# A change to a kernel

A Trainium2 kernel in raw Bass. Each change is traced through the code before it is run; then its result is given, and at the end why.

## The kernel

This version passes the check below. Parts that the changes do not touch are left out, as marked.

~~~python
from contextlib import ExitStack
import concourse.bass as bass
from concourse import mybir
F32 = mybir.dt.float32
F32R = mybir.dt.float32r
ALU = mybir.AluOpType
ACT = mybir.ActivationFunctionType
AX_X = mybir.AxisListType.X
P = 128
EPS = 1e-5
REPLACED = -3.0e38
FFN_SCALING = 32.0 / 16
class Tile:
    def __init__(self, number, rounds=None):
        self.number, self.rounds = number, rounds
    def __add__(self, k):
        return Tile(self.number + k, self.rounds)
    @property
    def parity(self):
        return self.number % 2
# ... lines 21 to 29 stand in the diff
def after_apart(engine, semaphore, value):
    after(engine, semaphore, value)
    engine.nop(nofuse=True)
def flamingo_block(nc, x, ctx, g_xattn, g_ffn, Wq, Wk, Wv, Wskip, A, B, Wr, out):
    batches, C, N = x.shape
    M = ctx.shape[2]
    K, RANK, D = A.shape
    TILES = batches * C // P
    NCH = N // P
    DCH = D // P
    KR = K * RANK
# ... lines 41 to 48 stand in the diff
    out_t = out.rearrange("(t b) c n -> t (b c) n", b=2)
# ... lines 50 to 52 left out
    with ExitStack() as stack:
        def sb(name, shape, dt=F32):
            return stack.enter_context(nc.sbuf_tensor(name, shape, dt))
        def bank(name):
            return stack.enter_context(nc.psum_tensor(name, [P, 512], F32))
        def sem(name):
            return stack.enter_context(nc.semaphore(name))
# ... lines 60 to 63 left out
        wr = sb("wr", [K, D])
        a_raw = sb("a_raw", [P, KCH, D])
        b_raw = sb("b_raw", [P, DCH, P * RANK])
# ... lines 67 to 79 stand in the diff
        xt = [sb(f"xt{u}", [P, N]) for u in range(2)]
        ct = [sb(f"ct{u}", [P, M]) for u in range(2)]
        xn = sb("xn", [P, N])
        xn_hi = [sb(f"xn_hi{u}", [P, N], F32R) for u in range(2)]
        xn_lo = [sb(f"xn_lo{u}", [P, N], F32R) for u in range(2)]
# ... lines 85 to 95 left out
        prob_n = sb("prob_n", [P, 2, 4, M])
# ... lines 97 to 108 stand in the diff
        top16 = sb("top16", [P, 2 * TOP])
        minus_top = sb("minus_top", [P, 1])
        gate_exp = sb("gate_exp", [P, K])
# ... lines 112 to 128 stand in the diff
        vs_in = sem("vs_in")
        wr_in = sem("wr_in")
        a_in = sem("a_in")
# ... lines 132 to 150 stand in the diff
        b_lo_made = sem("b_lo_made")
        g_made = sem("g_made")
        v_made = sem("v_made")
# ... lines 154 to 162 stand in the diff
        xn_hi_made = sem("xn_hi_made")
        exp_made = sem("exp_made")
        pt_hi_made = sem("pt_hi_made")
# ... lines 166 to 171 stand in the diff
        v_lo_made = sem("v_lo_made")
        max_made = sem("max_made")
        rec_made = sem("rec_made")
        pt_lo_made = sem("pt_lo_made")
# ... lines 176 to 183 stand in the diff
        rstd1_step = sem("rstd1_step")
# ... lines 185 to 198 stand in the diff
        A_GROUPS = 2 * DCH
        b_view = b_raw[:].rearrange("p c (d j r) -> p c j d r", j=KCH, r=RPC)
        def a_group(g):
            return g % DCH, g // DCH
        block = stack.enter_context(nc.Block())
        @block.sync
        def _(sp):
# ... lines 206 to 210 left out
            sp.dma_start(xt[0][:], x_t[0]).then_inc(x_in[0], 16)
            sp.dma_start(wq[:], Wq).then_inc(qk_in, 16)
            sp.dma_start(wk2[:], Wk.unsqueeze(1).to_broadcast([C, 2, C])).then_inc(qk_in, 16)
            sp.dma_start(wv2[:], Wv.unsqueeze(1).to_broadcast([C, 2, C])).then_inc(vs_in, 16)
            sp.dma_start(ct[0][:], ctx_t[0]).then_inc(ctx_in[0], 16)
            sp.dma_start(ws2[:], Wskip.unsqueeze(1).to_broadcast([C, 2, C])).then_inc(vs_in, 16)
            sp.dma_start(wr[:], Wr).then_inc(wr_in, 16)
            sp.dma_start(xt[1][:], x_t[1]).then_inc(x_in[1], 16)
            sp.dma_start(ct[1][:], ctx_t[1]).then_inc(ctx_in[1], 16)
            for r in range(RPC):
                sp.dma_start(a_raw[r * K:(r + 1) * K, :, :], A_v[r]).then_inc(a_in, 16)
            load_b(0)
# ... lines 223 to 242 stand in the diff
            nc.gpsimd.memset(minus_half[:], -0.5).then_inc(const_made, 1)
            pool.wait_ge(const_made, 1)
            nc.gpsimd.affine_select(out=ident[:], in_=ident[:], compare_op=ALU.not_equal, fill=1.0, base=0,
                                    pattern=[[-1, P]], channel_multiplier=1).then_inc(const_made, 1)
            def split_b(c):
                pool.wait_ge(b_hi_made, c + 1)
                nc.gpsimd.tensor_tensor(b_lo[:, :, c * P:(c + 1) * P], b_view[:, c, :, :, 0],
                                        b_hi[:, :, c * P:(c + 1) * P].bitcast(F32), ALU.subtract).then_inc(b_lo_made, 1)
            def inverse_deviation(p):
                after_apart(pool, ln1_step, p.count(2, 2))
                nc.gpsimd.tensor_scalar(rstd1[:, 1:2], mean_var1[:, 1:2], EPS, None, ALU.add).then_inc(rstd1_step, 1)
                after(pool, rstd1_step, p.count(2, 1))
                nc.gpsimd.tensor_tensor(rstd1[:, 0:1], rstd1[:, 1:2], minus_half[:], ALU.pow).then_inc(rstd1_step, 1)
            def split_xn(p):
                after(pool, xn_hi_made, p.count(1, 1))
                nc.gpsimd.tensor_tensor(xn_lo[p.parity][:], xn[:], xn_hi[p.parity][:].bitcast(F32), ALU.subtract).then_inc(xn_lo_made, 1)
# ... lines 259 to 286 stand in the diff
            for n, g in enumerate((g_xattn, g_ffn)):
                act.dma_start(gates_in[:, n:n + 1], g.rearrange("(a n) -> a n", a=1).to_broadcast([P, 1])).then_inc(g_in, 16)
            act.wait_ge(g_in, 32)
            nc.scalar.activation(tanh_g[:], gates_in[:], ACT.Tanh).then_inc(tanh_made, 1)
# ... lines 291 to 297 stand in the diff
                act.wait_ge(b_in[c], 16 * RPC)
                nc.scalar.activation(b_hi[:, :, c * P:(c + 1) * P], b_view[:, c, :, :, 0], ACT.Copy).then_inc(b_hi_made, 1)
            def split_xn(p):
                after(act, xn_made, p.count(1, 1))
                nc.scalar.activation(xn_hi[p.parity][:], xn[:], ACT.Copy).then_inc(xn_hi_made, 1)
            def split_g(p, bank):
                after(act, g_made, p.count(1, 1))
                for b in range(2):
                    g = nc.scalar.activation(g_hi[p.parity][b * C:(b + 1) * C, b, :], bank[b * C:(b + 1) * C, 0:M], ACT.Copy)
                g.then_inc(g_hi_made, 1)
            def split_v(p, bank):
                after(act, v_made, p.count(1, 1))
                nc.scalar.activation(v_hi[p.parity][:].rearrange(v_blocks, c=C)[:, ::3, :],
# ... lines 311 to 324 stand in the diff
                    for q in range(4):
# ... lines 326 to 348 stand in the diff
                    split_a(range(6, A_GROUPS))
                if prep:
# ... lines 351 to 377 stand in the diff
            for u in range(2):
# ... lines 379 to 384 left out
            nc.vector.memset(ws_bd[:], 0.0).then_inc(zeroed, 1)
# ... lines 386 to 392 stand in the diff
            def split_g(p, bank):
                for b in range(2):
                    own = slice(b * C, (b + 1) * C)
                    g = nc.vector.tensor_tensor(g_lo[p.parity][own, b, :], bank[own, 0:M], g_hi[p.parity][own, b, :].bitcast(F32), ALU.subtract)
                g.then_inc(g_lo_made, 1)
            def split_v(p, bank):
                nc.vector.tensor_tensor(v_lo[p.parity][:].rearrange(v_blocks, c=C)[:, ::3, :], bank[:, P:2 * P].rearrange(v_blocks, c=C),
                                        v_hi[p.parity][:].bitcast(F32).rearrange(v_blocks, c=C)[:, ::3, :], ALU.subtract).then_inc(v_lo_made, 1)
            def statistics(p):
                after(dve, x_in[p.parity], p.dma_count(1))
                nc.vector.bn_stats(stats1[:], xt[p.parity][:]).then_inc(ln1_step, 1)
                after_apart(dve, ln1_step, p.count(2, 1))
                nc.vector.bn_aggr(mean_var1[:], stats1[:]).then_inc(ln1_step, 1)
            def normalize(p):
                after(dve, rstd1_step, p.count(2, 2))
                after(dve, ln1_step, p.count(2, 2))
                after(dve, xn_lo_made, p.count(1))
                nc.vector.tensor_scalar(xn[:], xt[p.parity][:], mean_var1[:, 0:1], rstd1[:, 0:1], ALU.subtract, ALU.mult).then_inc(xn_made, 1)
            statistics(Tile(0))
            dve.wait_ge(zeroed, 11)
            dve.wait_ge(qk_t, 1)
            for b in range(2):
                own = slice(b * C, (b + 1) * C)
# ... lines 416 to 425 stand in the diff
                nc.vector.tensor_scalar(wv_bd[own, own], ps_e[1][own, 0:C], tanh_g[own, 0:1], None, ALU.mult).then_inc(wv_ready, 1)
            for b in range(2):
                own = slice(b * C, (b + 1) * C)
                nc.vector.tensor_scalar(ws_bd[own, own], ps_e[1][own, C:2 * C], tanh_g[own, 0:1], None, ALU.mult).then_inc(ws_ready, 1)
            statistics(Tile(1))
# ... lines 431 to 436 left out
            nc.vector.tensor_tensor(ws_lo[:], ws_bd[:], ws_hi[:].bitcast(F32), ALU.subtract).then_inc(ws_ready, 1)
# ... lines 438 to 464 stand in the diff
                                            axis=AX_X, op=ALU.max, negate=True).then_inc(max_made, 1)
                def reciprocals(s):
                    after(dve, exp_made, i.count(2, s + 1))
                    nc.vector.reciprocal(prob_rec[:, s, :], prob_sum[:, s, :]).then_inc(rec_made, 1)
                def pt_half(s):
                    after(dve, pt_hi_made, i.count(2, s + 1))
# ... lines 471 to 535 stand in the diff
                    nc.vector.match_replace(scores_less8[:], top16[:, 0:TOP], scores[:], REPLACED).then_inc(top_step, 1)
                    after_apart(dve, top_step, f.count(9, 3))
                    nc.vector.max(top16[:, TOP:2 * TOP], scores_less8[:]).then_inc(top_step, 1)
# ... lines 539 to 544 stand in the diff
                                                   accum_out=gate_sum[:]).then_inc(top_step, 1)
# ... lines 546 to 564 stand in the diff
            pe.wait_ge(const_made, 3)
# ... lines 566 to 570 left out
            nc.tensor.transpose(ps_e[1][:, C:2 * C], ws2[:].rearrange(flat), ident[0:C, 0:C]).then_inc(vs_t, 1)
            def a_transposes(groups):
                pe.wait_ge(a_in, 16 * RPC)
                for g in groups:
                    if g >= 3:
                        pe.wait_ge(a_lo_made, g - 2)
                    c, half = a_group(g)
# ... lines 578 to 581 left out
            def g_product(p, bank):
                after(pe, ctx_in[p.parity], p.dma_count(1))
                nc.tensor.matmul(bank[:, 0:M], qk_bd[:], ct[p.parity][:], start=True, stop=True).then_inc(g_made, 1)
# ... lines 585 to 598 stand in the diff
            def split_product(dst, hi_l, lo_l, hi_r, lo_r, start, stop):
# ... lines 600 to 608 stand in the diff
                        n = (2 * s + q) * P
                        w = split_product(ps_e[s][:, q * 2 * M:(q + 1) * 2 * M],
# ... lines 611 to 614 left out
                def prob_transposes(s):
                    after(pe, norm_made, i.count(2, s + 1))
                    after(pe, pt_lo_made, i.count(2, s))
                    for q in range(2):
# ... lines 619 to 702 stand in the diff
                    for b in range(2):
                        half = slice(b * P, (b + 1) * P)
                        w = split_product(ps_yx[:], v_hi[u][:, half], v_lo[u][:, half], pt_hi[:, b], pt_lo[:, b], False, b == 1)
# ... lines 706 to 717 stand in the diff
def kernel(**inputs):
# ... lines 719 to 731 left out
~~~

## The check

Each version is built for the chip and then run in the instruction-level simulator with its race detector on. The run must end, and the outputs must be finite and agree with the reference within bounds. A version can fail by a data race, a semaphore race, a deadlock, NaN or inf, wrong values, a read of memory that it has not written, or a refusal by the build. The simulator fills memory that was never written with NaN and refuses most reads of bytes that still belong to an earlier tile.

## Change 1, to the kernel above

~~~diff
--- before.py
+++ after.py
@@ -21,9 +21,11 @@
     def count(self, per_tile, more=0):
         fixed = per_tile * self.number + more
         return fixed if self.rounds is None else self.rounds * (2 * per_tile) + fixed
+    def pair_count(self, per_pair, more=0):
+        fixed = per_pair * (self.number // 2) + more
+        return fixed if self.rounds is None else self.rounds * per_pair + fixed
     def dma_count(self, more=0):
-        fixed = 16 * (self.number // 2 + more)
-        return fixed if self.rounds is None else self.rounds * 16 + fixed
+        return self.pair_count(16, 16 * more)
 def after(engine, semaphore, value):
     if not isinstance(value, int) or value > 0:
         engine.wait_ge(semaphore, value)
@@ -41,8 +43,7 @@
     KCH = KR // P
     RPC = P // K
     TOP = 8
-    H_BLOCKS = [(0, 6), (6, 12), (12, 17)]
-    FIRST_FULL, LAST_FULL = 4, TILES - 3
+    FIRST_FULL, LAST_FULL = 4, TILES - 2
     PREPARED = 2
     ROUNDS = (LAST_FULL - FIRST_FULL + 1) // 2
     x_t = x.rearrange("(t b) c n -> t (b c) n", b=2)
@@ -67,13 +68,15 @@
         gates_in = sb("gates_in", [P, 2])
         ident = sb("ident", [P, P])
         tanh_g = sb("tanh_g", [P, 2])
+        gate_factor = sb("gate_factor", [P, 1])
         qk_bd = sb("qk_bd", [P, P])
         wv_bd = sb("wv_bd", [P, P])
         ws_bd = sb("ws_bd", [P, P])
         ws_hi = sb("ws_hi", [P, P], F32R)
         ws_lo = sb("ws_lo", [P, P], F32R)
-        a_hi = sb("a_hi", [P, DCH, K + KR], F32R)
-        a_lo = sb("a_lo", [P, DCH, K + KR], F32R)
+        wr_t = sb("wr_t", [P, DCH, K])
+        a_hi = sb("a_hi", [P, DCH, KR], F32R)
+        a_lo = sb("a_lo", [P, DCH, KR], F32R)
         b_hi = sb("b_hi", [P, KCH, D], F32R)
         b_lo = sb("b_lo", [P, KCH, D], F32R)
         minus_half = sb("minus_half", [P, 1])
@@ -97,12 +100,14 @@
         pt_hi = sb("pt_hi", [P, 2, N], F32R)
         pt_lo = sb("pt_lo", [P, 2, N], F32R)
         x1 = [sb(f"x1_{u}", [P, N]) for u in range(2)]
+        x1_held = [sb(f"x1_held{u}", [P, N]) for u in range(2)]
         stats2 = sb("stats2", [P, 6])
         mean_var2 = sb("mean_var2", [P, 2])
         rstd2 = sb("rstd2", [P, 2])
         xf = sb("xf", [P, N])
-        xft_hi = sb("xft_hi", [P, NCH, P], F32R)
-        xft_lo = sb("xft_lo", [P, NCH, P], F32R)
+        xft = sb("xft", [P, NCH, P])
+        xft_hi = sb("xft_hi", [P, NCH, 2 * P], F32R)
+        xft_lo = sb("xft_lo", [P, NCH, 2 * P], F32R)
         scores = sb("scores", [P, K])
         scores_less8 = sb("scores_less8", [P, K])
         scores_less16 = sb("scores_less16", [P, K])
@@ -112,17 +117,21 @@
         gate = sb("gate", [P, K])
         gate_sum = sb("gate_sum", [P, 1])
         gate_rec = sb("gate_rec", [P, 1])
-        out_scale = [sb(f"out_scale{u}", [P, 1]) for u in range(2)]
-        hg = sb("hg", [P, KR])
-        hgt_hi = sb("hgt_hi", [P, KCH, P], F32R)
-        hgt_lo = sb("hgt_lo", [P, KCH, P], F32R)
+        gates = sb("gates", [P, 2, K])
+        gates_t = sb("gates_t", [P, 2 * P])
+        hg = sb("hg", [P, 2, 4 * P])
+        hgt_hi = sb("hgt_hi", [P, KCH, 2 * P], F32R)
+        hgt_lo = sb("hgt_lo", [P, KCH, 2 * P], F32R)
         result = [sb(f"result{u}", [P, N]) for u in range(2)]
         ps_e = [bank("ps_e0"), bank("ps_e1")]
         ps_pt = bank("ps_pt")
         ps_yx = bank("ps_yx")
-        ps_h = [bank("ps_h0"), bank("ps_h1"), bank("ps_h2")]
+        ps_gv = bank("ps_gv")
+        ps_h = [bank("ps_h0"), bank("ps_h1")]
         ps_out = bank("ps_out")
-        ps_gv = ps_h[2]
+        ps_result = [ps_h[0], ps_out]
+        ps_scores = [ps_out, ps_h[1]]
+        ps_gates = [ps_h[1], ps_out]
         v_blocks = "p (q c) -> p q c"
         qk_in = sem("qk_in")
         g_in = sem("g_in")
@@ -132,19 +141,19 @@
         b_in = [sem(f"b_in{c}") for c in range(DCH)]
         x_in = [sem(f"x_in{u}") for u in range(2)]
         ctx_in = [sem(f"ctx_in{u}") for u in range(2)]
-        stored = [sem(f"stored{u}") for u in range(2)]
+        stored = sem("stored")
         const_made = sem("const_made")
         tanh_made = sem("tanh_made")
+        factor_made = sem("factor_made")
         zeroed = sem("zeroed")
         qk_t = sem("qk_t")
         vs_t = sem("vs_t")
-        wr_t = sem("wr_t")
+        wr_transposed = sem("wr_transposed")
         a_t = sem("a_t")
         qk_ready = sem("qk_ready")
         wv_ready = sem("wv_ready")
         ws_ready = sem("ws_ready")
-        wr_hi_made = sem("wr_hi_made")
-        wr_lo_made = sem("wr_lo_made")
+        wr_t_made = sem("wr_t_made")
         a_hi_made = sem("a_hi_made")
         a_lo_made = sem("a_lo_made")
         b_hi_made = sem("b_hi_made")
@@ -154,9 +163,10 @@
         e_made = sem("e_made")
         pt_made = sem("pt_made")
         y_made = sem("y_made")
-        xft_made = sem("xft_made")
+        xf_turned = sem("xf_turned")
+        scores_made = sem("scores_made")
+        gates_turned = sem("gates_turned")
         h_made = sem("h_made")
-        hgt_made = sem("hgt_made")
         out_made = sem("out_made")
         g_hi_made = sem("g_hi_made")
         v_hi_made = sem("v_hi_made")
@@ -166,6 +176,7 @@
         xft_hi_made = sem("xft_hi_made")
         gate_exp_made = sem("gate_exp_made")
         hgt_hi_made = sem("hgt_hi_made")
+        held = sem("held")
         ln1_step = sem("ln1_step")
         xn_made = sem("xn_made")
         g_lo_made = sem("g_lo_made")
@@ -176,8 +187,10 @@
         x1_made = sem("x1_made")
         ln2_step = sem("ln2_step")
         xf_made = sem("xf_made")
+        xft_made = sem("xft_made")
         xft_lo_made = sem("xft_lo_made")
         top_step = sem("top_step")
+        gates_t_made = sem("gates_t_made")
         hg_made = sem("hg_made")
         hgt_lo_made = sem("hgt_lo_made")
         result_made = sem("result_made")
@@ -185,14 +198,16 @@
         xn_lo_made = sem("xn_lo_made")
         norm_made = sem("norm_made")
         rstd2_step = sem("rstd2_step")
+        def stages(number):
+            return (PREPARED <= number + 1 < TILES,) + tuple(0 <= number - back < TILES for back in range(4))
         def steps(engine, step):
             for i in range(FIRST_FULL):
-                step(Tile(i), PREPARED <= i + 1 < TILES, 0 <= i < TILES, 0 <= i - 1 < TILES, 0 <= i - 2 < TILES)
+                step(Tile(i), *stages(i))
             with engine.Fori(0, ROUNDS) as rounds:
                 for u in range(2):
-                    step(Tile(FIRST_FULL + u, rounds), True, True, True, True)
-            for i in range(LAST_FULL + 1, TILES + 2):
-                step(Tile(i), PREPARED <= i + 1 < TILES, 0 <= i < TILES, 0 <= i - 1 < TILES, 0 <= i - 2 < TILES)
+                    step(Tile(FIRST_FULL + u, rounds), True, True, True, True, True)
+            for i in range(FIRST_FULL + 2 * ROUNDS, TILES + 3):
+                step(Tile(i), *stages(i))
         def is_step(i, number):
             return i.rounds is None and i.number == number
         a_banks = [ps_h[1], ps_out, ps_h[0]]
@@ -223,20 +238,20 @@
             load_b(1)
             load_b(2)
             load_b(3)
-            def step(i, prep, attend, middle, last):
+            def step(i, prep, attend, route, second, third):
+                o = i + -3
                 if attend and (i.rounds is not None or i.number + 2 < TILES):
                     after(sp, v_made, i.count(1, 1))
                     t2 = (i + 2).count(1)
                     sp.dma_start(ct[i.parity][:], ctx_t[t2]).then_inc(ctx_in[i.parity], 16)
-                if last:
-                    after(sp, result_made, (i + -2).count(1, 1))
-                    sp.dma_start(out_t[(i + -2).count(1)], result[i.parity][:]).then_inc(stored[i.parity], 16)
+                if third:
+                    after(sp, result_made, o.count(1, 1))
+                    sp.dma_start(out_t[o.count(1)], result[o.parity][:]).then_inc(stored, 16)
                 if attend and (i.rounds is not None or i.number + 2 < TILES):
                     after(sp, x1_made, i.count(1, 1))
                     sp.dma_start(xt[i.parity][:], x_t[t2]).then_inc(x_in[i.parity], 16)
             steps(sp, step)
-            for u in range(2):
-                sp.wait_ge(stored[u], 16 * (TILES // 2))
+            sp.wait_ge(stored, 16 * TILES)
         @block.gpsimd
         def _(pool):
             nc.gpsimd.memset(ident[:], 0.0).then_inc(const_made, 1)
@@ -259,28 +274,27 @@
             inverse_deviation(Tile(0))
             inverse_deviation(Tile(1))
             split_xn(Tile(1))
-            def step(i, prep, attend, middle, last):
+            def step(i, prep, attend, route, second, third):
                 if attend:
                     for s in range(2):
                         after(pool, rec_made, i.count(2, s + 1))
                         nc.gpsimd.tensor_tensor(prob_n[:, s], prob[:, s],
                                                 prob_rec[:, s, :].unsqueeze(2).to_broadcast([P, 4, M]), ALU.mult).then_inc(norm_made, 1)
-                if is_step(i, 0):
+                if is_step(i, 1):
                     split_b(0)
-                if is_step(i, 1):
-                    split_b(2)
                 if prep:
                     inverse_deviation(i + 1)
                     split_xn(i + 1)
                 if is_step(i, 1):
+                    split_b(1)
+                if is_step(i, 2):
+                    split_b(2)
                     split_b(3)
                 if attend:
                     after_apart(pool, ln2_step, i.count(2, 2))
                     nc.gpsimd.tensor_scalar(rstd2[:, 1:2], mean_var2[:, 1:2], EPS, None, ALU.add).then_inc(rstd2_step, 1)
                     after(pool, rstd2_step, i.count(2, 1))
                     nc.gpsimd.tensor_tensor(rstd2[:, 0:1], rstd2[:, 1:2], minus_half[:], ALU.pow).then_inc(rstd2_step, 1)
-                if is_step(i, 0):
-                    split_b(1)
             steps(pool, step)
         @block.scalar
         def _(act):
@@ -291,7 +305,7 @@
             def split_a(groups):
                 for g in groups:
                     c, half = a_group(g)
-                    col = K + half * 512
+                    col = half * 512
                     act.wait_ge(a_t, g + 1)
                     nc.scalar.activation(a_hi[:, c, col:col + 512], a_banks[g % 3][:], ACT.Copy).then_inc(a_hi_made, 1)
             def split_b(c):
@@ -311,14 +325,15 @@
                                      bank[:, P:2 * P].rearrange(v_blocks, c=C), ACT.Copy).then_inc(v_hi_made, 1)
             act.wait_ge(zeroed, 8)
             split_xn(Tile(0))
-            split_g(Tile(0), ps_h[2])
+            split_g(Tile(0), ps_gv)
             split_g(Tile(1), ps_h[1])
             split_v(Tile(0), ps_out)
-            act.wait_ge(wr_t, 1)
-            nc.scalar.activation(a_hi[:, :, 0:K], ps_pt[:, 0:DCH * K].rearrange("p (c k) -> p c k", c=DCH), ACT.Copy).then_inc(wr_hi_made, 1)
+            act.wait_ge(wr_transposed, 1)
+            nc.scalar.activation(wr_t[:], ps_pt[:, 0:DCH * K].rearrange("p (c k) -> p c k", c=DCH), ACT.Copy).then_inc(wr_t_made, 1)
             split_xn(Tile(1))
             split_v(Tile(1), ps_h[0])
-            def step(i, prep, attend, middle, last):
+            def step(i, prep, attend, route, second, third):
+                f, t, pair = i + -1, i + -2, i + (-2 - i.parity)
                 def exps(s):
                     after(act, max_made, i.count(2, s + 1))
                     after(act, norm_made, i.count(2, s - 1))
@@ -326,23 +341,26 @@
                         e = nc.scalar.activation(prob[:, s, q], ps_e[s][:, q * M:(q + 1) * M], ACT.Exp,
                                                  bias=minus_max[:, s, q:q + 1], accum_out=prob_sum[:, s, q:q + 1])
                     e.then_inc(exp_made, 1)
-                def hgt_half(s):
-                    after(act, hgt_made, (i + -2).count(2, s + 1))
-                    nc.scalar.activation(hgt_hi[:, 4 * s:4 * s + 4], ps_h[s][:].rearrange("p (c t) -> p c t", c=4), ACT.Copy).then_inc(hgt_hi_made, 1)
+                def high_hg(g):
+                    after(act, hg_made, pair.pair_count(4, g + 1))
+                    if g == 0:
+                        after(act, out_made, pair.count(1))
+                    nc.scalar.activation(hgt_hi[:, 2 * g:2 * g + 2, :].rearrange("p j t -> p (j t)"), hg[:, g % 2, :],
+                                         ACT.Copy).then_inc(hgt_hi_made, 1)
                 def pt_half(s):
                     after(act, pt_made, i.count(2, s + 1))
                     nc.scalar.activation(pt_hi[:, :, s * 256:(s + 1) * 256], ps_pt[:].rearrange("p (b n) -> p b n", b=2), ACT.Copy).then_inc(pt_hi_made, 1)
-                def xft():
-                    after(act, xft_made, (i + -1).count(1, 1))
-                    nc.scalar.activation(xft_hi[:].rearrange("p c t -> p (c t)"), ps_yx[:], ACT.Copy).then_inc(xft_hi_made, 1)
-                if last:
-                    hgt_half(0)
+                def high_xft():
+                    after(act, xft_made, f.count(1, 1))
+                    after(act, h_made, f.pair_count(4))
+                    nc.scalar.activation(xft_hi[:, :, f.parity * P:(f.parity + 1) * P], xft[:], ACT.Copy).then_inc(xft_hi_made, 1)
+                odd = i.parity == 1
                 if attend:
                     exps(0)
-                if last:
-                    hgt_half(1)
-                if is_step(i, 1):
-                    xft()
+                if odd and third:
+                    high_hg(2)
+                if route and not odd:
+                    high_xft()
                 if attend:
                     exps(1)
                 if is_step(i, 1):
@@ -351,27 +369,35 @@
                     after(act, v_made, (i + 1).count(1, 1))
                     split_g(i + 1, ps_gv)
                     split_v(i + 1, ps_gv)
-                if is_step(i, 1):
-                    split_b(3)
+                if second:
+                    after(act, x1_made, t.count(1, 1))
+                    after(act, result_made, (i + -4).count(1, 1))
+                    nc.scalar.activation(x1_held[i.parity][:], x1[i.parity][:], ACT.Copy).then_inc(held, 1)
+                if odd and third:
+                    high_hg(3)
                 if attend:
                     pt_half(0)
-                if middle and not is_step(i, 1):
-                    xft()
+                if route and odd:
+                    high_xft()
                 if is_step(i, 0):
                     split_a(range(0, 2))
+                if route:
+                    after(act, top_step, f.count(9, 5))
+                    nc.scalar.activation(gate_exp[:], scores[:], ACT.Exp, bias=minus_top[:]).then_inc(gate_exp_made, 1)
                 if prep:
                     split_xn(i + 1)
                 if attend:
                     pt_half(1)
                 if is_step(i, 0):
-                    split_a(range(2, 5))
+                    split_a(range(2, 6))
                     split_b(0)
-                    split_a(range(5, 6))
                     split_b(1)
+                if is_step(i, 1):
                     split_b(2)
-                if middle:
-                    after(act, top_step, (i + -1).count(9, 5))
-                    nc.scalar.activation(gate_exp[:], scores[:], ACT.Exp, bias=minus_top[:]).then_inc(gate_exp_made, 1)
+                    split_b(3)
+                if not odd and second:
+                    high_hg(0)
+                    high_hg(1)
             steps(act, step)
         @block.vector
         def _(dve):
@@ -386,7 +412,7 @@
             def split_a(groups):
                 for g in groups:
                     c, half = a_group(g)
-                    col = K + half * 512
+                    col = half * 512
                     dve.wait_ge(a_hi_made, g + 1)
                     nc.vector.tensor_tensor(a_lo[:, c, col:col + 512], a_banks[g % 3][:],
                                             a_hi[:, c, col:col + 512].bitcast(F32), ALU.subtract).then_inc(a_lo_made, 1)
@@ -416,10 +442,11 @@
                 nc.vector.tensor_scalar(qk_bd[own, own], ps_e[0][own, 0:C], float(C) ** -0.5, None, ALU.mult).then_inc(qk_ready, 1)
             normalize(Tile(0))
             dve.wait_ge(g_hi_made, 1)
-            split_g(Tile(0), ps_h[2])
+            split_g(Tile(0), ps_gv)
             dve.wait_ge(xn_hi_made, 1)
             nc.vector.tensor_tensor(xn_lo[0][:], xn[:], xn_hi[0][:].bitcast(F32), ALU.subtract).then_inc(xn_lo_made, 1)
             dve.wait_ge(tanh_made, 1)
+            nc.vector.tensor_scalar(gate_factor[:], tanh_g[:, 1:2], FFN_SCALING, None, ALU.mult).then_inc(factor_made, 1)
             dve.wait_ge(vs_t, 1)
             for b in range(2):
                 own = slice(b * C, (b + 1) * C)
@@ -438,27 +465,26 @@
             def rest_of_setup():
                 dve.wait_ge(v_hi_made, 1)
                 split_v(Tile(0), ps_out)
-                dve.wait_ge(wr_hi_made, 1)
-                nc.vector.tensor_tensor(a_lo[:, :, 0:K], ps_pt[:, 0:DCH * K].rearrange("p (c k) -> p c k", c=DCH),
-                                        a_hi[:, :, 0:K].bitcast(F32), ALU.subtract).then_inc(wr_lo_made, 1)
                 dve.wait_ge(v_hi_made, 2)
                 split_v(Tile(1), ps_h[0])
-            def step(i, prep, attend, middle, last):
-                p, f, o = i + 1, i + -1, i + -2
-                def gate_bank(t, s):
-                    first, end = H_BLOCKS[s]
-                    skip = 1 if s == 0 else 0
-                    after(dve, h_made, t.count(3, s + 1))
-                    after(dve, hgt_made, t.count(2, -1 if s == 0 else 0))
-                    after(dve, top_step, t.count(9, 7))
-                    n = end - first - skip
-                    nc.vector.tensor_tensor(hg[:, (first + skip - 1) * K:(end - 1) * K].rearrange("p (r k) -> p r k", k=K),
-                                            ps_h[s][:, skip * K:(end - first) * K].rearrange("p (r k) -> p r k", k=K),
-                                            gate[:].unsqueeze(1).to_broadcast([P, n, K]), ALU.mult).then_inc(hg_made, 1)
-                def hgt_half(s):
-                    after(dve, hgt_hi_made, o.count(2, s + 1))
-                    nc.vector.tensor_tensor(hgt_lo[:, 4 * s:4 * s + 4], ps_h[s][:].rearrange("p (c t) -> p c t", c=4),
-                                            hgt_hi[:, 4 * s:4 * s + 4].bitcast(F32), ALU.subtract).then_inc(hgt_lo_made, 1)
+            def step(i, prep, attend, route, second, third):
+                p, f, o = i + 1, i + -1, i + -3
+                pair = i + (-2 - i.parity)
+                def multiply(g):
+                    after(dve, h_made, pair.pair_count(4, g + 1))
+                    after(dve, hgt_lo_made, pair.pair_count(4, g - 1))
+                    if g == 0:
+                        dve.wait_ge(gates_t_made, pair.count(1, 2))
+                    nc.vector.tensor_tensor(hg[:, g % 2, :].rearrange("p (j t) -> p j t", j=2),
+                                            ps_h[g % 2][:].rearrange("p (j t) -> p j t", j=2),
+                                            gates_t[:].unsqueeze(1).to_broadcast([P, 2, 2 * P]), ALU.mult).then_inc(hg_made, 1)
+                def low_hg(g):
+                    after(dve, hgt_hi_made, pair.pair_count(4, g + 1))
+                    if g == 0:
+                        after(dve, out_made, pair.count(1))
+                    nc.vector.tensor_tensor(hgt_lo[:, 2 * g:2 * g + 2, :].rearrange("p j t -> p (j t)"), hg[:, g % 2, :],
+                                            hgt_hi[:, 2 * g:2 * g + 2, :].rearrange("p j t -> p (j t)").bitcast(F32),
+                                            ALU.subtract).then_inc(hgt_lo_made, 1)
                 def largest(s):
                     after(dve, e_made, i.count(2, s + 1))
                     nc.vector.tensor_reduce(minus_max[:, s, :], ps_e[s][:].rearrange("p (q m) -> p q m", q=4),
@@ -471,65 +497,28 @@
                     half = slice(s * 256, (s + 1) * 256)
                     nc.vector.tensor_tensor(pt_lo[:, :, half], ps_pt[:].rearrange("p (b n) -> p b n", b=2),
                                             pt_hi[:, :, half].bitcast(F32), ALU.subtract).then_inc(pt_lo_made, 1)
-                def xft():
-                    after(dve, xft_hi_made, f.count(1, 1))
-                    nc.vector.tensor_tensor(xft_lo[:].rearrange("p c t -> p (c t)"), ps_yx[:],
-                                            xft_hi[:].rearrange("p c t -> p (c t)").bitcast(F32), ALU.subtract).then_inc(xft_lo_made, 1)
                 def normalize_x1():
                     after(dve, rstd2_step, f.count(2, 2))
                     after(dve, ln2_step, f.count(2, 2))
                     nc.vector.tensor_scalar(xf[:], x1[f.parity][:], mean_var2[:, 0:1], rstd2[:, 0:1], ALU.subtract, ALU.mult).then_inc(xf_made, 1)
-                if last:
-                    gate_bank(o, 2)
-                if middle and not is_step(i, 1):
-                    normalize_x1()
-                if attend:
-                    largest(0)
-                if is_step(i, 1):
-                    split_a(range(5, 6))
-                    normalize_x1()
-                if last:
-                    hgt_half(0)
-                if attend:
-                    largest(1)
-                if is_step(i, 0):
-                    rest_of_setup()
-                if is_step(i, 1):
-                    xft()
-                if attend:
-                    reciprocals(0)
-                if last:
-                    hgt_half(1)
-                if attend:
-                    reciprocals(1)
-                if is_step(i, 1):
-                    split_a(range(6, A_GROUPS))
-                if prep:
-                    after(dve, v_hi_made, p.count(1, 1))
-                    split_g(p, ps_gv)
-                    split_v(p, ps_gv)
-                    statistics(p)
-                if attend:
-                    pt_half(0)
-                if middle and not is_step(i, 1):
-                    xft()
-                if is_step(i, 0):
-                    split_a(range(0, 2))
-                if prep:
-                    normalize(p)
-                if attend:
-                    pt_half(1)
-                if is_step(i, 0):
-                    split_a(range(2, 5))
-                if last:
+                def copy_xft():
+                    after(dve, xf_turned, f.count(1, 1))
+                    after(dve, scores_made, f.count(1))
+                    after(dve, xft_lo_made, f.count(1))
+                    nc.vector.tensor_copy(xft[:].rearrange("p c t -> p (c t)"), ps_yx[:]).then_inc(xft_made, 1)
+                def low_xft():
+                    after(dve, xft_hi_made, f.count(1, 1))
+                    after(dve, h_made, f.pair_count(4))
+                    own = slice(f.parity * P, (f.parity + 1) * P)
+                    nc.vector.tensor_tensor(xft_lo[:, :, own], xft[:], xft_hi[:, :, own].bitcast(F32), ALU.subtract).then_inc(xft_lo_made, 1)
+                def finish():
                     after(dve, out_made, o.count(1, 1))
-                    after(dve, stored[i.parity], o.dma_count())
-                    after(dve, top_step, o.count(9, 9))
-                    nc.vector.scalar_tensor_tensor(result[i.parity][:], ps_out[:], out_scale[i.parity][:], x1[i.parity][:],
-                                                   ALU.mult, ALU.add).then_inc(result_made, 1)
-                if middle:
-                    after(dve, h_made, f.count(3, 1))
-                    nc.vector.tensor_copy(scores[:], ps_h[0][:, 0:K]).then_inc(top_step, 1)
+                    after(dve, held, o.count(1, 1))
+                    after(dve, stored, o.count(16))
+                    nc.vector.tensor_tensor(result[o.parity][:], ps_result[o.parity][:], x1_held[o.parity][:], ALU.add).then_inc(result_made, 1)
+                def top_scores():
+                    after(dve, scores_made, f.count(1, 1))
+                    nc.vector.tensor_copy(scores[:], ps_scores[f.parity][:, 0:K]).then_inc(top_step, 1)
                     after_apart(dve, top_step, f.count(9, 1))
                     nc.vector.max(top16[:, 0:TOP], scores[:]).then_inc(top_step, 1)
                     after_apart(dve, top_step, f.count(9, 2))
@@ -539,6 +528,7 @@
                     nc.vector.tensor_scalar(minus_top[:], top16[:, 0:1], -1.0, None, ALU.mult).then_inc(top_step, 1)
                     after_apart(dve, top_step, f.count(9, 5))
                     nc.vector.match_replace(scores_less16[:], top16[:, TOP:2 * TOP], scores_less8[:], REPLACED).then_inc(top_step, 1)
+                def make_gates():
                     after(dve, top_step, f.count(9, 6))
                     after(dve, gate_exp_made, f.count(1, 1))
                     nc.vector.scalar_tensor_tensor(gate[:], scores_less16[:], REPLACED, gate_exp[:], ALU.is_le, ALU.mult,
@@ -546,19 +536,80 @@
                     after(dve, top_step, f.count(9, 7))
                     nc.vector.reciprocal(gate_rec[:], gate_sum[:]).then_inc(top_step, 1)
                     after(dve, top_step, f.count(9, 8))
-                    nc.vector.tensor_scalar(out_scale[f.parity][:], gate_rec[:], tanh_g[:, 1:2], FFN_SCALING,
+                    after(dve, gates_turned, f.count(1))
+                    nc.vector.tensor_scalar(gates[:], gate[:].unsqueeze(1).to_broadcast([P, 2, K]), gate_rec[:], gate_factor[:],
                                             ALU.mult, ALU.mult).then_inc(top_step, 1)
-                    gate_bank(f, 0)
+                odd = i.parity == 1
+                if route:
+                    normalize_x1()
+                if attend:
+                    largest(0)
+                if odd and third:
+                    multiply(2)
+                if attend:
+                    largest(1)
+                if route:
+                    copy_xft()
+                if is_step(i, 0):
+                    rest_of_setup()
+                if attend:
+                    reciprocals(0)
+                if odd and third:
+                    low_hg(2)
+                if is_step(i, 1):
+                    split_a(range(6, A_GROUPS))
+                if prep:
+                    after(dve, v_hi_made, p.count(1, 1))
+                    split_g(p, ps_gv)
+                    split_v(p, ps_gv)
+                    statistics(p)
+                if route and not odd:
+                    low_xft()
+                if attend:
+                    reciprocals(1)
+                if odd and third:
+                    multiply(3)
+                if not odd and third:
+                    finish()
+                if route:
+                    top_scores()
+                if odd and third:
+                    low_hg(3)
+                if attend:
+                    pt_half(0)
+                if route and odd:
+                    low_xft()
+                if is_step(i, 0):
+                    split_a(range(0, 2))
+                if route:
+                    make_gates()
+                if prep:
+                    normalize(p)
+                if attend:
+                    pt_half(1)
+                if is_step(i, 0):
+                    split_a(range(2, 5))
+                if odd and third:
+                    finish()
+                if route:
+                    after(dve, gates_turned, f.count(1, 1))
+                    nc.vector.tensor_copy(gates_t[:, f.parity * P:(f.parity + 1) * P], ps_gates[f.parity][:, 0:P]).then_inc(gates_t_made, 1)
+                if not odd and second:
+                    multiply(0)
+                    multiply(1)
                 if attend:
                     after(dve, y_made, i.count(1, 1))
+                    after(dve, held, (i + -2).count(1, 1))
                     nc.vector.tensor_tensor(x1[i.parity][:], ps_yx[:], xt[i.parity][:], ALU.add).then_inc(x1_made, 1)
-                if middle:
-                    gate_bank(f, 1)
-                if attend:
                     after(dve, x1_made, i.count(1, 1))
                     nc.vector.bn_stats(stats2[:], x1[i.parity][:]).then_inc(ln2_step, 1)
                     after_apart(dve, ln2_step, i.count(2, 1))
                     nc.vector.bn_aggr(mean_var2[:], stats2[:]).then_inc(ln2_step, 1)
+                if is_step(i, 0):
+                    split_a(range(5, 6))
+                if not odd and second:
+                    low_hg(0)
+                    low_hg(1)
             steps(dve, step)
         @block.tensor
         def _(pe):
@@ -585,14 +636,14 @@
             def v_product(p, bank):
                 nc.tensor.matmul(bank[:, P:2 * P], ct[p.parity][:], wv_bd[:], start=True, stop=True).then_inc(v_made, 1)
             pe.wait_ge(qk_ready, 2)
-            g_product(Tile(0), ps_h[2])
+            g_product(Tile(0), ps_gv)
             g_product(Tile(1), ps_h[1])
             pe.wait_ge(wv_ready, 2)
             v_product(Tile(0), ps_out)
             pe.wait_ge(wr_in, 16)
             for c in range(DCH):
                 w = nc.tensor.transpose(ps_pt[:, c * K:(c + 1) * K], wr[:, c * P:(c + 1) * P], ident[0:K, 0:K])
-            w.then_inc(wr_t, 1)
+            w.then_inc(wr_transposed, 1)
             v_product(Tile(1), ps_h[0])
             pe.wait_ge(zeroed, 11)
             pe.wait_ge(ws_ready, 2)
@@ -600,9 +651,9 @@
                 nc.tensor.matmul(dst, hi_l, hi_r, start=start, stop=False)
                 nc.tensor.matmul(dst, hi_l, lo_r, start=False, stop=False)
                 return nc.tensor.matmul(dst, lo_l, hi_r, start=False, stop=stop)
-            def step(i, prep, attend, middle, last):
-                p, f, o = i + 1, i + -1, i + -2
-                u = i.parity
+            def step(i, prep, attend, route, second, third):
+                p, f, u = i + 1, i + -1, i.parity
+                pair = i + (-2 - i.parity)
                 def energies(s):
                     after(pe, exp_made, i.count(2, s - 1))
                     for q in range(2):
@@ -619,84 +670,98 @@
                         for b in range(2):
                             w = nc.tensor.transpose(ps_pt[:, b * 256 + q * P:b * 256 + (q + 1) * P], prob_n[:, s, 2 * q + b, :], ident[:])
                     w.then_inc(pt_made, 1)
-                def hg_transposes(s):
-                    after(pe, hg_made, o.count(3, 2 + s))
-                    for j in range(4):
-                        w = nc.tensor.transpose(ps_h[s][:, j * P:(j + 1) * P], hg[:, (4 * s + j) * P:(4 * s + j + 1) * P], ident[:])
-                    w.then_inc(hgt_made, 1)
-                def out_half(s):
-                    after(pe, hgt_lo_made, o.count(2, s + 1))
-                    for j in range(4 * s, 4 * s + 4):
-                        w = split_product(ps_out[:], hgt_hi[:, j], hgt_lo[:, j], b_hi[:, j], b_lo[:, j], j == 0, j == KCH - 1)
-                    return w
-                def h_bank(s):
-                    first, end = H_BLOCKS[s]
-                    cols = slice(first * K, end * K)
-                    for c in range(DCH):
-                        w = split_product(ps_h[s][:, 0:(end - first) * K], xft_hi[:, c], xft_lo[:, c],
-                                          a_hi[:, c, cols], a_lo[:, c, cols], c == 0, c == DCH - 1)
-                    w.then_inc(h_made, 1)
                 def xf_transposes():
                     after(pe, xf_made, f.count(1, 1))
                     for c in range(NCH):
                         w = nc.tensor.transpose(ps_yx[:, c * P:(c + 1) * P], xf[:, c * P:(c + 1) * P], ident[:])
-                    w.then_inc(xft_made, 1)
-                def first_h_bank():
-                    after(pe, xft_lo_made, f.count(1, 1))
-                    after(pe, hgt_lo_made, f.count(2, -1))
-                    h_bank(0)
-                def second_h_bank():
-                    after(pe, hgt_lo_made, f.count(2, 0))
-                    h_bank(1)
-                if last:
-                    hg_transposes(0)
+                    w.then_inc(xf_turned, 1)
+                def score_product():
+                    after(pe, xft_made, f.count(1, 1))
+                    after(pe, gates_t_made, f.count(1))
+                    for c in range(DCH):
+                        w = nc.tensor.matmul(ps_scores[f.parity][:, 0:K], xft[:, c], wr_t[:, c], start=c == 0, stop=c == DCH - 1)
+                    w.then_inc(scores_made, 1)
+                def gate_transpose():
+                    after(pe, top_step, f.count(9, 9))
+                    if odd and third:
+                        after(pe, hg_made, pair.pair_count(4, 4))
+                    if not odd:
+                        after(pe, result_made, (i + -3).count(1, 1))
+                    nc.tensor.transpose(ps_gates[f.parity][:, 0:P], gates[:].rearrange("p r k -> p (r k)"), ident[:]).then_inc(gates_turned, 1)
+                def hidden(g):
+                    if g == 0:
+                        after(pe, xft_lo_made, pair.count(1, 2))
+                        after(pe, result_made, pair.count(1, -1))
+                    if g == 1:
+                        after(pe, top_step, pair.count(9, 10))
+                    if g >= 2:
+                        after(pe, hg_made, pair.pair_count(4, g - 1))
+                    for n in range(2):
+                        rows = slice((2 * g + n) * P, (2 * g + n + 1) * P)
+                        for c in range(DCH):
+                            w = split_product(ps_h[g % 2][:, n * 2 * P:(n + 1) * 2 * P], a_hi[:, c, rows], a_lo[:, c, rows],
+                                              xft_hi[:, c], xft_lo[:, c], c == 0, c == DCH - 1)
+                    w.then_inc(h_made, 1)
+                def out_quarter(pair, n):
+                    t, half = n // 2, n % 2
+                    after(pe, hgt_lo_made, pair.pair_count(4, 2 * half + 2))
+                    if n == 0:
+                        after(pe, hg_made, pair.pair_count(4, 3))
+                    if n == 2:
+                        after(pe, top_step, f.count(9, 1))
+                    own = slice(t * P, (t + 1) * P)
+                    for j in range(4 * half, 4 * half + 4):
+                        w = split_product(ps_result[t][:], hgt_hi[:, j, own], hgt_lo[:, j, own], b_hi[:, j], b_lo[:, j], j == 0, j == KCH - 1)
+                    if half == 1:
+                        w.then_inc(out_made, 1)
+                def large_product(n):
+                    if not odd and second:
+                        hidden(n)
+                    if odd and third:
+                        out_quarter(pair, n)
+                odd = i.parity == 1
                 if attend:
                     after(pe, xn_lo_made, i.count(1, 1))
                     after(pe, g_lo_made, i.count(1, 1))
                     energies(0)
                     energies(1)
-                if is_step(i, 1):
+                if route:
                     xf_transposes()
-                if last:
-                    hg_transposes(1)
                 if is_step(i, 1):
                     a_transposes(range(6, A_GROUPS))
                 if prep:
                     after(pe, v_lo_made, p.count(1))
                     g_product(p, ps_gv)
                     v_product(p, ps_gv)
-                if middle and not is_step(i, 1):
-                    xf_transposes()
-                if is_step(i, 1):
-                    pe.wait_ge(wr_lo_made, 1)
-                    pe.wait_ge(a_lo_made, 6)
-                    first_h_bank()
-                if last:
-                    if is_step(i, 2):
-                        pe.wait_ge(b_lo_made, DCH)
-                    after(pe, result_made, o.count(1))
-                    out_half(0)
-                if attend:
-                    if is_step(i, 0):
-                        pe.wait_ge(wr_lo_made, 1)
+                if is_step(i, 3):
+                    pe.wait_ge(b_lo_made, DCH)
+                if third:
+                    if odd:
+                        hidden(3)
+                    else:
+                        out_quarter(pair + -2, 3)
+                if route:
+                    if is_step(i, 1):
+                        pe.wait_ge(a_lo_made, A_GROUPS)
+                    score_product()
+                if is_step(i, 0):
+                    pe.wait_ge(wr_t_made, 1)
+                if attend:
                     prob_transposes(0)
-                if is_step(i, 1):
-                    pe.wait_ge(a_lo_made, A_GROUPS)
-                    second_h_bank()
                 if is_step(i, 0):
                     pe.wait_ge(v_lo_made, 2)
                     a_transposes(range(0, 2))
-                if last:
-                    out_half(1).then_inc(out_made, 1)
+                large_product(0)
                 if attend:
                     prob_transposes(1)
                 if is_step(i, 0):
                     a_transposes(range(2, 5))
                     pe.wait_ge(ws_ready, 4)
-                if middle and not is_step(i, 1):
-                    first_h_bank()
-                if attend:
-                    after(pe, xft_lo_made, i.count(1))
+                large_product(1)
+                if route:
+                    gate_transpose()
+                if attend:
+                    after(pe, xft_made, i.count(1))
                     split_product(ps_yx[:], ws_hi[:], ws_lo[:], xn_hi[u][:], xn_lo[u][:], True, False)
                     after(pe, v_lo_made, i.count(1, 1))
                     after(pe, pt_lo_made, i.count(2, 2))
@@ -706,12 +771,9 @@
                     w.then_inc(y_made, 1)
                 if is_step(i, 0):
                     a_transposes(range(5, 6))
-                if middle:
-                    if not is_step(i, 1):
-                        second_h_bank()
-                    if prep:
-                        after(pe, v_lo_made, p.count(1, 1))
-                    h_bank(2)
+                large_product(2)
+                if odd and third and not attend:
+                    out_quarter(pair, 3)
             steps(pe, step)
 INPUTS = ["x", "ctx_1024", "g_xattn", "g_ffn", "L0_xattn_Wq", "L0_xattn_Wk", "L0_xattn_Wv", "L0_xattn_Wskip",
           "L0_ffn_A", "L0_ffn_B", "L0_ffn_Wr"]
~~~

### Trace

1. Hunks in diff order.
 - `Tile`: `pair_count` is added and `dma_count` is rewritten on it.
 - Constants: `LAST_FULL` becomes `TILES - 2`; `H_BLOCKS` goes.
 - SBUF: new `gate_factor`, `wr_t`, `x1_held`, `xft`, `gates`, `gates_t`; `a_hi/a_lo` narrow; `xft_hi/lo` and `hgt_hi/lo` widen to `2 * P`; `hg` is halved in two; `out_scale` goes.
 - PSUM: `ps_gv` gets its own bank; `ps_h` has two; `ps_result`, `ps_scores`, `ps_gates` alias `ps_h[0]`, `ps_h[1]`, `ps_out`.
 - Semaphores: one `stored`; new `factor_made`, `held`, `scores_made`, `gates_turned`, `gates_t_made`, `xf_turned`, `wr_t_made`.
 - `steps`: five flags, range to `TILES + 3`.
 - SP: stores tile i-3.
 - Pool: `split_b` calls move.
 - ACT: `high_hg`, `high_xft`, the `x1_held` copy.
 - DVE: `multiply`, `low_hg`, `copy_xft`, `low_xft`, `finish`, `make_gates`, `gates_t`.
 - PE: `score_product`, `gate_transpose`, `hidden`, `out_quarter`, reordered step.

2. Counters and ranges. With number 4 in round r, `pair = i + (-2 - i.parity)` has number 2; number 5 also gives 2. `pair_count(4, g + 1)` is then 4r + 4 + g + 1, four groups per pair, which is right. `dma_count(more)` is 16 * (number // 2) + 16 * more, as before. `TILES` is not printed as a number, but the old final wait `16 * (TILES // 2)` on each of two parities describes an even split, and pairing also presumes an even count. With TILES = 16, `ROUNDS` = (14 - 4 + 1) // 2 = 5, so the loop covers 4 to 13 and the tail 14 to 18. At 13, `prep` needs 14 < 16 and the prefetch reaches tile 15. The range closes.

3. PSUM count: `ps_e` 2, `ps_pt`, `ps_yx`, `ps_gv`, `ps_h` 2, `ps_out`: eight banks of 512 fp32, exactly eight. The SBUF total cannot be formed, since lines are left out.

4. Is `ps_h[1]` overwritten early? For pair (2k, 2k+1): at even step 2k+2, `score_product` of f = 2k+1 writes `ps_h[1]` after `gates_t_made >= f.count(1)` = 2k+1, so the gates of tile 2k have been copied out. `hidden(1)` waits `top_step >= pair.count(9, 10)` = 18k+10, which is 9(2k+1)+1, the scores copy of that f. `hidden(3)` waits `hg_made >= 4k+2`, and the later `gate_transpose` waits `hg_made >= 4k+4`. Closed.

5. Is `ps_h[0]` safe? `hidden(0)` waits `result_made >= 2k-1`, so the result of tile 2k-2 has been read. `hidden(2)` waits `hg_made >= 4k+1`. `out_quarter` n = 0 waits `hg_made >= 4k+3`, covering the read by `multiply(2)`. Closed.

6. Setup and low-precision operands. `wr_t` is written by ACT and PE waits `wr_t_made` in step 0 before reusing `ps_pt`. `score_product` in step 1 waits `a_lo_made >= A_GROUPS`, so the borrowed banks are free. `b_lo` is awaited in step 3 (`b_lo_made, DCH`), after Pool's step 2 `split_b(3)`, whose `b_hi` comes from ACT in step 1. `gate_factor` is written by DVE and read on DVE many instructions later, after waits on later DVE increments; `factor_made` itself is never waited on. The code already relies on a later increment standing for an earlier instruction of the loop, as in `g.then_inc(g_lo_made, 1)`, and the Trainium skill calls the DVE queue strict FIFO. It says one intervening operation removes a stale read. No fault appears.

7. Do `xft_hi/lo` lose data? At odd step 2k+3, f = 2k+2 writes the even half after `h_made >= f.pair_count(4)` = 4k+4, which is `hidden(3)` of the previous pair, issued earlier in that step on PE. `hidden(0)` waits `xft_lo_made >= 2k+2`. Closed. For `xft`, `copy_xft` waits `scores_made` and `xft_lo_made` of the earlier tile; the latter follows the ACT read.

8. Does a cycle arise? Even step: DVE `multiply(0)` needs `gates_t_made`, which needs `gate_transpose`, which needs `make_gates` on DVE and, at even i, `result_made` of i-3 from `finish`, both earlier on DVE. `finish` needs `out_made`, from quarter 3 early in the PE step. `hidden(2)` then needs `multiply(0)`, which DVE reaches before its `y_made` wait. Odd step: PE `out_quarter(pair, 1)` needs `low_hg(3)`, which sits after `top_scores`; that needs `score_product`, already issued. No cycle.

9. Stores: `after(dve, stored, o.count(16))` asks for all stores before o. No store of o can have been issued then, so the shared semaphore's value 16 * o means all have landed. `x1_held` waits `result_made` of i-4, and DVE's `x1` rewrite waits `held`. Closed.

10. Which steps run `out_quarter(..., 3)`? Two sites do. Early in the step: `if third: if odd: hidden(3) else: out_quarter(pair + -2, 3)`. At the end: `if odd and third and not attend: out_quarter(pair, 3)`.
 - First trips: i = 3 is odd, third, attending; the end site is skipped. i = 4: `pair` is 2, `pair + -2` is 0, so quarter 3 of tiles 0, 1 runs once.
 - Middle: i = 13 skips, i = 14 runs it for pair 10. Once each.
 - Last, TILES = 16: i = 17 is odd, third (17 - 3 = 14 < 16) and not attending, so the end site runs quarter 3 of pair 14. Then i = 18 is in `range(..., TILES + 3)`; third holds (18 - 3 = 15 < 16) and it is even; `pair` = 16, `pair + -2` = 14. Quarter 3 of pair 14 runs a second time.

11. Does anything hold back the second run? Its only wait is `hgt_lo_made >= 4 * 7 + 4` = 32, already met; the n == 0 and n == 2 waits do not apply. It issues `split_product(ps_result[1][:], ...)` for j = 4 to 7 with `start` False, so it adds half of the product to `ps_out` again, and raises `out_made` to 17.
 On DVE at i = 18, `finish` has o = 15 and waits `out_made >= o.count(1, 1)` = 16, which the first run at i = 17 satisfies. It then reads `ps_result[1]`, that is `ps_out`, in `nc.vector.tensor_tensor(result[o.parity][:], ...)`. PE's next instructions write the same bank. No wait orders the two either way: DVE does not ask for 17, and PE does not wait on `result_made` there. The Trainium skill's PSUM page says a TensorE write and a VectorE read of one bank and quadrant at once raise a collision, with wrong data read.
 The result does not depend on TILES = 16: any even TILES gives i = TILES + 1 and TILES + 2 the same two calls.

12. Weighing. Bank reuse, pair counts and step order close, with the tail excepted. The doubled quarter 3 leaves a PE write and a DVE read of `ps_out` unordered on every schedule. Wrong values for the last tile are the possible consequence, but the race detector should meet the unordered pair first. The forecast is a data race on `ps_out` in the final step.

Verdict before the run: it fails with a data race (chance of passing: 6 in 100).

### Result

The version deadlocked.

~~~text
DeadlockException: Deadlock detected!
simulate(): machine quiescent with 40 timeline(s) still parked — deadlock:
  core 0 I-1478: parked on SemWait { wait: SyncWait { sync_type: semaphore, id: 139, ant_name: Some("out_made"), wait_mode: sem_ge_imm, wait_value: Some(16), wait_reg: None }, receive_overhead_ns: 11 }
  core 0 I-155: parked on SemWait { wait: SyncWait { sync_type: semaphore, id: 165, ant_name: Some("result_made"), wait_mode: sem_ge_imm, wait_value: Some(16), wait_reg: None }, receive_overhead_ns: 0 }
  core 0 I-2649: parked on SemWait { wait: SyncWait { sync_type: semaphore, id: 161, ant_name: Some("top_step"), wait_mode: sem_ge_imm, wait_value: Some(145), wait_reg: None }, receive_overhead_ns: 29 }
~~~

## Trying a fix

I-2649 waits for `top_step` 145, which is 9 * 16 + 1. Only `out_quarter` with n == 2 asks for it, through the added `after(pe, top_step, f.count(9, 1))` at i = 17, where f is 16. `route` is false there, so `top_scores` never runs and `top_step` ends at 144. Quarter 3 is never reached: `out_made` stays at 15 under I-1478's wait for 16 in `finish` at i = 18, and `result_made` stays at 15 under I-155's 16, the last store's wait. The wait protects scores in `ps_out` and must apply only while `route` holds. Behind it lies the repeat of steps 10 and 11: quarter 3 of pair 14 at i = 17 and i = 18. The end site goes, since the even step already serves every pair.

~~~diff
--- before.py
+++ after.py
@@ -708,5 +708,5 @@
                     if n == 0:
                         after(pe, hg_made, pair.pair_count(4, 3))
-                    if n == 2:
+                    if n == 2 and route:
                         after(pe, top_step, f.count(9, 1))
                     own = slice(t * P, (t + 1) * P)
@@ -773,6 +773,4 @@
                     a_transposes(range(5, 6))
                 large_product(2)
-                if odd and third and not attend:
-                    out_quarter(pair, 3)
             steps(pe, step)
 INPUTS = ["x", "ctx_1024", "g_xattn", "g_ffn", "L0_xattn_Wq", "L0_xattn_Wk", "L0_xattn_Wv", "L0_xattn_Wskip",
~~~

At i = 17 no scores enter `ps_out`. Its last reader, the `gates_t` copy of tile 15, precedes `multiply(0)`, whose `hg_made` 29 PE awaited in `hidden(2)` at i = 16, so quarter 2 stays ordered. Quarter 3 then runs once, at i = 18, and raises `out_made` to 16 for `finish`. Later waits close by count. The remaining risk is a fault elsewhere, in values or an unordered pair, that the deadlock hid. Chance of passing: 88 in 100.

The patched version passed the check.

The pass bears out the cure of the missing count: in steps that route, the wait on `top_step` stays, and at i = 17 it guards nothing. It does not prove the second hunk, which no run tested alone; the patched version was not run on a chip. Nothing of the change is given up: the last pair's quarter 3, which the code named at both i = 17 and i = 18, is now issued only at i = 18. Keeping it at i = 17 and barring the even-step call at i = 18 is another place.

## Why change 1 failed

A wait for at least a count ends only if that many increments are made; here each routed tile gives nine, and steps without `route` give none. Before the change, scores went through `ps_h[0]`, and after the transposes of A in steps 0 and 1 `ps_out` held only output products. Apart from the setup wait on `b_lo_made` at step 2, `out_half` and its call waited only on counts of their own tile o, under `last`. A chip would hang too: the Trainium skill on debugging hangs names unsatisfiable semaphore waits as a usual cause.

The doubled quarter has its own rule: where the `has_written` bits are still set, as here with no `start=True` between the two runs of quarter 3, a matmul with `start=False` adds to a sum already made, so each accumulating block may be issued only once per sum. By the printed code, the repeat would add half of tile 15's product again.

The trace in hindsight. Step 10 went wrong: it listed i = 17 but followed only quarter 3, assuming that PE arrives there. `large_product(2)` comes just before it and calls `out_quarter(pair, 2)`, whose `top_step` wait was never evaluated in the tail. Step 8 looked for cycles only in steady steps and closed with "No cycle"; step 11 mentioned the n == 2 wait only to set it aside for quarter 3.

The check needed was to compare that wait's value at f = 16 with nine increments for each of 16 tiles, since `top_scores` and `make_gates` stand under `if route`.

The doubled quarter 3 is a real second fault by the printed code, but no run reached it. Step 11's claim that the first run satisfies `out_made` 16 is false for the failing version. Step 12's "on every schedule" and its forecast of a data race fall with it, since no schedule of that version reaches quarter 3 of the last pair. The patched version issues that quarter once, in the even step.

To carry over. When the stages of a pipeline or their waits change, evaluate every wait in each tail step against the total its semaphore can reach, above all a wait counted by one stage's tile but executed under another stage's flag.
